# A change to a kernel

A Trainium2 kernel in raw Bass. Each change is traced through the code before it is run; then its result is given, and at the end why.

## The inputs

From the reference program:

~~~python
kernel_name = 'mk_flamingo_gated_d4_seqx_r8_f1e2d4'
~~~

The reference program's inputs, by name, type and shape:

~~~text
x: float32 [8, 128, 256]
ctx_2048: float32 [8, 128, 256]
mask_BxS2_ff1: float32 [8, 128]
g_xattn: float32 [4]
g_ffn: float32 [4]
L0_xattn_wq: float32 [256, 256]
L0_xattn_bq: float32 [256]
L0_xattn_wkv: float32 [512, 256]
L0_xattn_bkv: float32 [512]
L0_xattn_wp: float32 [256, 256]
L0_xattn_bp: float32 [256]
L0_ffn_W_router: float32 [256, 8]
L0_ffn_W_gate: float32 [256, 688]
L0_ffn_W_up: float32 [256, 688]
L0_ffn_W_down: float32 [688, 256]
L0_ffn_sA_gate: float32 [256, 8]
L0_ffn_sB_gate: float32 [8, 688]
L0_ffn_sA_up: float32 [256, 8]
L0_ffn_sB_up: float32 [8, 688]
L0_ffn_sA_down: float32 [688, 8]
L0_ffn_sB_down: float32 [8, 256]
L0_ffn_A_gate: float32 [8, 256, 8]
L0_ffn_B_gate: float32 [8, 8, 688]
L0_ffn_A_up: float32 [8, 256, 8]
L0_ffn_B_up: float32 [8, 8, 688]
L0_ffn_A_down: float32 [8, 688, 8]
L0_ffn_B_down: float32 [8, 8, 256]
L0_ffn_expert_bias: float32 [8]
L1_xattn_Wq: float32 [256, 256]
L1_xattn_bq: float32 [256]
L1_xattn_Wkv: float32 [256, 512]
L1_xattn_bkv: float32 [512]
L1_xattn_Wp: float32 [256, 256]
L1_xattn_bp: float32 [256]
L1_ffn_w1: float32 [704, 256]
L1_ffn_w2: float32 [704, 256]
L1_ffn_w3: float32 [256, 704]
L2_ffn_gate_w: float32 [16, 256]
L2_ffn_w_gate: float32 [16, 256, 176]
L2_ffn_w_up: float32 [16, 256, 176]
L2_ffn_w_down: float32 [16, 176, 256]
L2_ffn_ws_gate: float32 [256, 352]
L2_ffn_ws_up: float32 [256, 352]
L2_ffn_ws_down: float32 [352, 256]
L3_xattn_Wq: float32 [256, 256]
L3_xattn_bq: float32 [256]
L3_xattn_Wk: float32 [256, 256]
L3_xattn_bk: float32 [256]
L3_xattn_Wv: float32 [256, 256]
L3_xattn_bv: float32 [256]
L3_xattn_Wqf: float32 [64, 16]
L3_xattn_Wkf: float32 [64, 16]
L3_xattn_Wo: float32 [256, 256]
L3_xattn_bo: float32 [256]
L3_ffn_weight: float32 [256, 256]
L3_ffn_scale: float32 [256]
L3_ffn_expert_masks: float32 [32, 256, 256]
L3_ffn_router_w: float32 [32, 256]
~~~

## The kernel

This version passes the check below. Parts that the changes do not touch are left out, as marked.

~~~python
from contextlib import ExitStack
import concourse.bass as bass
from concourse import mybir
ALU = mybir.AluOpType
ACT = mybir.ActivationFunctionType
AX = mybir.AxisListType
F32 = mybir.dt.float32
BF16 = mybir.dt.bfloat16
FP16 = mybir.dt.float16
I32 = mybir.dt.int32
P = 128
NB = 8
S = 128
D = 256
DC = D // P
T = NB * S
# ... lines 17 to 22 stand in the diff
Q_MIN = 1e-8
E0, R0, F0 = 8, 8, 688
# ... lines 25 to 28 left out
E2, I2, CAP, IS2 = 16, 176, 128, 352
IH = I2 // 2
SLOTS = E2 * CAP
FD = 64
E3 = 32
# ... lines 34 to 38 left out
class Ring:
    def __init__(self, banks, full, evacuated):
        self.banks, self.full, self.evacuated = banks, full, evacuated
        self.filled = self.taken = 0
    def claim(self, pe, ahead=0):
        n = self.filled + ahead
        if n >= len(self.banks):
            pe.wait_ge(self.evacuated, n - len(self.banks) + 1)
        return self.banks[n % len(self.banks)]
    def fill(self, last_matmul):
        last_matmul.then_inc(self.full, 1)
        self.filled += 1
        return self.filled
    def take(self, eng):
        eng.wait_ge(self.full, self.taken + 1)
        self.taken += 1
        return self.banks[(self.taken - 1) % len(self.banks)]
    def release(self, last_read):
        last_read.then_inc(self.evacuated, 1)
        return self.taken
# ... lines 59 to 70 left out
        self.ap, self.at = ap, 0
    def tile(self, shape, dt=F32):
        n = 1
        for d in shape:
            n *= d
        size = (n * (4 if dt in (F32, I32) else 2) + 3) // 4
        v = self.ap[:, self.at:self.at + size]
        self.at += size
        assert self.at <= self.ap.shape[1], (self.at, self.ap.shape)
        if dt != F32:
            v = v.bitcast(dt)
        if len(shape) > 1:
            names = [f"d{i}" for i in range(len(shape))]
            v = v.rearrange(f"p ({' '.join(names)}) -> p {' '.join(names)}",
                            **{k: d for k, d in zip(names[1:], shape[1:])})
        return v
def bc(ap, shape):
    return ap.to_broadcast(shape)
def build(nc, A, out):
    ctx = ExitStack()
    with ctx:
        sems = {}
        def sig(name):
            if name not in sems:
                sems[name] = ctx.enter_context(nc.semaphore(name))
            return sems[name]
        def sb(name, shape, dt=F32):
            return ctx.enter_context(nc.sbuf_tensor(name, [P] + shape, dt))[...]
# ... lines 99 to 104 stand in the diff
        X = sb("X", [NB, D])
        xn = sb("xn", [NB, D])
# ... lines 107 to 113 stand in the diff
        identf = sb("identf", [P])
# ... lines 115 to 119 left out
        mask8 = sb("mask8", [8])
# ... lines 121 to 128 left out
        gates_raw = sb("gates_raw", [8])
# ... lines 130 to 134 left out
        q8 = sb("q8", [3, NB])
        am = sb("am", [P])
        qs = sb("qs", [P])
        qr = sb("qr", [P])
# ... lines 139 to 145 left out
        wfn = sb("wfn", [2, P])
# ... lines 147 to 156 left out
        w_q0, w_kv0, w_p0 = a.tile([DC, D]), a.tile([2 * DC, D]), a.tile([DC, D])
        wqT, wkT, wvT, wpT = [a.tile([DC, D]) for _ in range(4)]
        bq0, bk0 = a.tile([DC]), a.tile([DC])
        a.at = 6144
# ... lines 161 to 172 stand in the diff
        lt12 = a.tile([6 * D])
        sqk, invk = a.tile([NB, D]), a.tile([NB, D])
        a = Arena(weights)
        W1q, W1kv, W1p = a.tile([DC, D]), a.tile([DC, 2 * D]), a.tile([DC, D])
# ... lines 177 to 179 left out
        bv2, sv = a.tile([DC]), a.tile([DC])
# ... lines 181 to 183 left out
        a.at = 6208
        KT_odd = a.tile([NB, H // 2, P], BF16)
        k_stacks += [a.tile([H, 4, HD], BF16) for _ in range(3)]
        a.at = 10304
# ... lines 188 to 191 left out
        a.at = 12288
        QT, PE1 = a.tile([NB, H // 2, P], BF16), a.tile([2, T])
        a.at = 18928
        KT = [a.tile([NB, H // 2, P], BF16), KT_odd]
        a.at = 18928
# ... lines 197 to 211 left out
        a.at = 8576
# ... lines 213 to 216 left out
        a.at = 8576
# ... lines 218 to 224 left out
        gw, gwT = a.tile([D]), a.tile([DC, E2])
# ... lines 226 to 229 left out
        key_mask = a.tile([NB])
        rw, rwT = a.tile([D]), a.tile([DC, E3])
        w3n3, scale_row = a.tile([DC, D]), a.tile([D])
# ... lines 233 to 252 left out
        def norm_dve(dve, l, add, between=lambda t: None):
            for t in range(NB + 2):
                if t < NB:
                    done = add(t)
# ... lines 257 to 278 left out
        def keep_clock(pe, unread, times):
            columns = unread.shape[1]
            n = P if columns % P == 0 else columns // 2
            for _ in range(times):
                pe.matmul(unread.rearrange("p (a n) -> p a n", n=n), identh, bc(identh[:, 0:n].unsqueeze(1), [P, columns // n, n]),
                          start=True, stop=True)
        def tokens_T_pe(pe, src, ready, value, waits=(0, 0, 0, 0)):
# ... lines 286 to 288 left out
        def half_T_pe(pe, src, ready, value, g, waits=(0, 0, 0, 0)):
            for c in range(DC):
                bank = ring_a.claim(pe)
                for k in range(4):
                    if c == 0 and waits[k]:
                        keep_clock(pe, ring_a.claim(pe, 1), waits[k])
                    pe.wait_ge(ready, value(4 * g + k))
                    mm = pe.transpose(bank[:, k * P:(k + 1) * P],
                                      src[:, 4 * g + k, c * P:(c + 1) * P], identf)
                ids["xT", g] = ring_a.fill(mm)
# ... lines 299 to 312 left out
        def half_T_act(act, dst, g):
            for c in range(DC):
                bank = ring_a.take(act)
                ring_a.release(act.activation(dst[:, c, g * HALF:(g + 1) * HALF], bank, ACT.Copy))
        def tokens_T_act(act, dst, scale=None):
# ... lines 318 to 335 left out
        def qdq_dve(dve, step, tiles, scratch, ready, wait_tile):
            n = len(tiles)
            large, size, inv = (q8[:, i, 0:n] for i in range(3))
            for i, v in enumerate(tiles):
                wait_tile(i)
                step(dve.tensor_reduce(large[:, i:i + 1], v, AX.X, ALU.max, apply_absolute_value=True))
            step.wait()
            step(dve.tensor_scalar(size, large, 1.0 / 127.0, Q_MIN, ALU.mult, ALU.max))
            step.wait()
            step(dve.reciprocal(inv, size))
            step.wait()
            first = step.n
            for i, v in enumerate(tiles):
                step(dve.tensor_scalar(scratch[i], v, inv[:, i:i + 1], MAGIC, ALU.mult, ALU.add))
            for i, v in enumerate(tiles):
                step.wait(first + i + 1)
                dve.tensor_scalar(v, scratch[i], MAGIC, size[:, i:i + 1], ALU.subtract, ALU.mult).then_inc(ready, 1)
# ... lines 353 to 424 left out
        def down_pe(pe, w, cuts, lora=None, waits=0):
            for t in range(NB):
                if t == NB - 1:
                    keep_clock(pe, ring_a.claim(pe), waits)
# ... lines 429 to 449 left out
        def consts_pool(pool):
# ... lines 451 to 453 left out
            step(pool.affine_select(out=identf, in_=identf, compare_op=ALU.not_equal, fill=1.0, base=0,
                                    pattern=[[-1, P]], channel_multiplier=1))
# ... lines 456 to 462 stand in the diff
                step(pool.affine_select(out=v, in_=v, compare_op=ALU.not_equal, fill=1.0, base=0,
# ... lines 464 to 478 left out
            step(pool.iota(slot0, pattern=[[CAP, E2]], base=0, channel_multiplier=0,
                           allow_small_or_imprecise_dtypes=True))
            step(pool.iota(trash, pattern=[[2 * P, NB]], base=SLOTS, channel_multiplier=2,
# ... lines 482 to 488 stand in the diff
            for i in range(2):
# ... lines 490 to 496 stand in the diff
                half_T_pe(pe, cx, sig(f"cx{g}_loaded"), lambda t: 16, g)
# ... lines 498 to 502 left out
            def heads(w, x):
                for o in range(DC):
                    for g in range(2):
                        bank = ring_a.claim(pe)
                        for c in range(DC):
                            mm = pe.matmul(bank, w[:, c, o * P:(o + 1) * P], x[:, c, g * HALF:(g + 1) * HALF],
                                           start=(c == 0), stop=(c == DC - 1))
                        n = ring_a.fill(mm)
                return n
            ids["kT0"] = heads(wkT, cT)
            pe.wait_ge(sig("consts"), N_CONSTS)
            pe.wait_ge(sig("biases_split"), 1)
            for t in range(NB):
                bank = ring_a.claim(pe)
# ... lines 517 to 561 stand in the diff
            pe.wait_ge(ring_a.evacuated, ids["xT", 1])
            pe.wait_ge(sig("biases_split"), 2)
            project_pe(pe, wpT, "L0_xattn_bp")
        def xa0_act(act):
# ... lines 566 to 619 stand in the diff
            qdq_dve(dve, step, [xn[:, t, :] for t in range(NB)], [tmp[:, t, :] for t in range(NB)], sig("xq_ready"),
# ... lines 621 to 623 left out
            def scale_out(b, large0):
                size, inv = (q8[:, i, b:b + 1] for i in (1, 2))
                step.wait(large0)
                step(dve.tensor_scalar(size, q8[:, 0, b:b + 1], 1.0 / 127.0, Q_MIN, ALU.mult, ALU.max))
                step.wait()
                step(dve.reciprocal(inv, size))
                step.wait()
            def round_out(b):
                step(dve.tensor_scalar(tmp[:, b, :], xn[:, b, :], q8[:, 2, b:b + 1], MAGIC, ALU.mult, ALU.add))
# ... lines 633 to 666 stand in the diff
            norm_dve(dve, 1, add_to_x(dve, 0))
        CUTS0 = chunks(F0)
        def ff0_pe(pe):
# ... lines 670 to 674 left out
            pe.wait_ge(ring_a.evacuated, ids["xT", 1])
# ... lines 676 to 709 left out
            pe.wait_ge(ring_v.evacuated, z)
# ... lines 711 to 717 stand in the diff
            ring_a.release(act.activation(small[:, 0:NB * E0], bank[:, 0:NB * E0], ACT.Sigmoid))
# ... lines 719 to 725 left out
        def ff0_dve(dve, step):
# ... lines 727 to 750 left out
            dve.tensor_copy(w72[:, :, 1:, :], bc(sel.unsqueeze(3), [P, NB, E0, R0])).then_inc(sig("w72_ready"), 1)
# ... lines 752 to 835 left out
        inv = qr[:, 0:H]
# ... lines 837 to 1023 left out
            def step(j, c0):
                m, c = trails(j, c0, LAG_TURN)
                if m is not None and by_tensor(c):
                    wait_turn_pe(act, j, c)
                    act.activation(pt1(c, 1).rearrange("p s k q -> p (s k q)"), turn_bank, ACT.Copy).then_inc(sig("y1_copied"), 1)
                m, c = trails(j, c0, LAG_SPREAD)
                if m is not None and c % H == H - 1:
                    t = row_tile(j, c)
                    wait_step(act, "sums1_spread", t)
                    wait_step(act, "o1_read", t + -1)
                    act.activation(scale1.rearrange("p c q -> p (c q)"), psum[:, TURN_BANK, 0:DC * P], ACT.Copy)                       .then_inc(sig("scale1_ready"), 1)
                n, c = trails(j, c0, 0)
                if n is None:
                    return
                if isinstance(j, int) and c == LATE_AT["repeat"]:
                    repeat(LATE_PAIR)
                wait_step(act, "m1_ready", n)
                wait_step(act, "y1_ready", n + -3)
                act.activation(pe1(c), psum[:, score_banks(c), :].rearrange("p a b -> p (a b)"), ACT.Exp,
                               scale=-1.0, bias=am[:, bass.ds(n, 1)], accum_out=qs[:, bass.ds(n, 1)]).then_inc(sig("p1_ready"), 1)
# ... lines 1044 to 1457 left out
        def xa2_act(act):
# ... lines 1459 to 1479 left out
            for p in range(2 * STEPS2):
# ... lines 1481 to 1484 left out
                at = pair_banks(p)
# ... lines 1486 to 1494 left out
        def xa2_dve(dve, step):
# ... lines 1496 to 1503 left out
            def add(b):
# ... lines 1505 to 1511 left out
                dve.tensor_tensor(X[:, b, :], X[:, b, :], share, ALU.add).then_inc(sig("x2_added"), 1)
# ... lines 1513 to 1519 left out
        probs2, left2, hot2a, hot2b, scr2, place2 = (rout2(i) for i in range(6))
        col2 = [small[:, 6 * N2 + i * NB:6 * N2 + (i + 1) * NB] for i in range(16)]
        sel2 = route2[:, 0:N2 // 2].bitcast(BF16).rearrange("p (t e) -> p t e", e=E2)
        slots = [[route2[:, N2 // 2 + (2 * k + i) * NB:N2 // 2 + (2 * k + i + 1) * NB].bitcast(I32) for i in range(2)]
# ... lines 1524 to 1530 stand in the diff
            ring_a.fill(mm)
# ... lines 1532 to 1538 stand in the diff
            for t in range(NB):
                for u in range(t + 1):
                    mm = pe.matmul(bank[:, t * E2:(t + 1) * E2], tri if u == t else onesb, sel2[:, u, :],
# ... lines 1542 to 1578 left out
        def ff2_act(act):
            bank = ring_a.take(act)
# ... lines 1581 to 1587 stand in the diff
                if e >= 2:
                    act.wait_ge(ring_v.evacuated, ids["expert", 1, e - 2])
                ring_a.release(act.activation(sge[0:IH, e % 2, :, :].rearrange("p a b -> p (a b)"), bank[0:IH, 0:2 * P], ACT.Silu))
            for e in range(E2 + 2):
                if e < E2:
                    bank = ring_a.take(act)
                    if e >= 2:
                        act.wait_ge(ring_v.full, ids["expert", 1, e - 2])
# ... lines 1596 to 1604 left out
        def ff2_dve(dve, step):
# ... lines 1606 to 1608 left out
            shape = [P, NB, E2]
# ... lines 1610 to 1616 stand in the diff
            step.wait()
            step(dve.tensor_tensor(probs2, probs2, bc(m.unsqueeze(2), shape), ALU.mult))
# ... lines 1619 to 1675 left out
        def ff2_pool(pool):
            consts3_pool(pool)
            pool.wait_ge(sig("moe_in_zeroed"), 32)
            for k in range(2):
                pool.wait_ge(sig("routed"), 3 * (k + 1))
                for t in range(NB):
                    pool.indirect_dma_start(moe_in[:, :], bass.IndirectOffsetOnAxis(ap=slots[k][0][:, t:t + 1], axis=0),
                                            xn[:, t, :], None).then_inc(sig("scattered"), 16)
            for i in range(4):
                pool.wait_ge(sig(f"eo{i}_stored"), 16 * (E2 // 4))
# ... lines 1686 to 1694 left out
        def loads_ff2(sp):
            sp.wait_ge(sig("zeros_ready"), 1)
            zeros = xT.rearrange("p c (a n) -> p (c a) n", n=D)
            for i in range(2):
# ... lines 1699 to 1705 stand in the diff
            load(sp, Wsd[:, 0:full, :], A["L2_ffn_ws_down"][0:full * P, :].rearrange("(c p) n -> p c n", p=P), "shared_loaded")
            load(sp, Wsd[0:IS2 - full * P, full, :], A["L2_ffn_ws_down"][full * P:IS2, :], "shared_loaded")
            loads3(sp)
        def ff2_sp(sp):
# ... lines 1710 to 1717 left out
            for i in range(E2 // 4):
                if i == 3:
                    sp.wait_ge(ring_v.full, ids["shared_done"])
                load(sp, bnat[i], moe_in[i * 4 * P:(i + 1) * 4 * P, :].rearrange("(e p) n -> p e n", p=P),
                     f"bnat{i}_loaded")
            for e in range(E2):
# ... lines 1724 to 1729 stand in the diff
        def turn_masks_sp(sp, ep):
            sp.wait_ge(sig("wm_ready"), 2 * ep + 2)
            pair = WT[:, 2 * ep:2 * ep + 2, :, :].rearrange("p e c (o q) -> p (e c o) q", q=P)
            sp.dma_start_transpose(pair, wm[:, ep % WM_PAIRS, :, :, :, :].rearrange("p c k o n -> p (c k o n)"))\
# ... lines 1734 to 1743 stand in the diff
            ring_v.fill(mm)
            pe.wait_ge(ring_a.evacuated, n)
            def heads(i, x, at):
                for o in range(DC):
                    for g in range(2):
                        bank = ring_a.claim(pe)
                        for c in range(DC):
                            mm = pe.matmul(bank, w3T4[:, i, c, o * P:(o + 1) * P], x[:, c, g * HALF:(g + 1) * HALF],
                                           start=(c == 0), stop=(c == DC - 1))
                        ids[at] = ring_a.fill(mm)
# ... lines 1754 to 1761 left out
            def keys(b):
                banks = [ring_a.claim(pe, i) for i in range(2)]
# ... lines 1764 to 1819 left out
        def xa3_act(act):
# ... lines 1821 to 1827 stand in the diff
                for o in range(DC):
                    for g in range(2):
# ... lines 1830 to 1836 stand in the diff
                ring_a.release(act.activation(vaug[:, t, :, 0:HD], bank[:, 0:D].rearrange("p (h d) -> p h d", h=H), ACT.Identity,
                                              scale=key_mask[:, t:t + 1]))
            for b in range(NB):
# ... lines 1840 to 1843 left out
                if b >= 2:
                    act.wait_ge(ring_v.full, ids["kv", b - 2])
# ... lines 1846 to 1855 left out
        def masks_pool(pool, e0, e1):
            pool.wait_ge(sig("wq3_ready"), 1)
            for e in range(e0, e1):
# ... lines 1859 to 1862 left out
                pool.tensor_tensor(wm[:, ep % WM_PAIRS, :, k, :, :],
                                   mk[:, e % 6, :, :].rearrange("p o (c n) -> p c o n", c=DC),
                                   w3n3.rearrange("p o (c n) -> p c o n", c=DC), ALU.mult).then_inc(sig("wm_ready"), 1)
        def xa3_pool(pool):
            masks_pool(pool, 4, E3)
# ... lines 1868 to 1874 stand in the diff
            dve.wait_ge(sig("wq3_ready"), 1)
# ... lines 1876 to 1885 left out
        def xa3_dve(dve, step):
            for t in range(NB):
                bank = ring_v.take(dve)
                o = bank[:, 0:H * HA].rearrange("p (h d) -> p h d", h=H)
                den, inv = am[:, t * H:(t + 1) * H], qr[:, t * H:(t + 1) * H]
# ... lines 1891 to 1894 left out
                ring_v.release(dve.tensor_tensor(xn[:, t, :].rearrange("p (h d) -> p h d", h=H), o[:, :, 0:HD],
# ... lines 1896 to 1912 stand in the diff
                    sp.wait_ge(sig("wm_ready"), e - 5)
# ... lines 1914 to 1921 left out
        WALK = NB + EP3 - 1
        N_WALK = WALK + 1
        probs3 = small[:, 0:N3].rearrange("p (t e) -> p t e", e=E3)
        scr3 = small[:, N3:2 * N3].rearrange("p (t e) -> p t e", e=E3)
# ... lines 1926 to 1944 left out
        over_tiles, finished = a.tile([NB, EP3], BF16), a.tile([NB], I32)
# ... lines 1946 to 1952 stand in the diff
            ring_a.fill(mm)
            mm = tokens_logits_pe(pe, 7, rwT, E3, 3)
# ... lines 1955 to 1968 left out
            for g in range(2):
                for i, x in enumerate(xnat):
                    banks = [ring_a.claim(pe)]
                    if ring_a.filled + 1 >= len(ring_a.banks):
                        pe.wait_ge(ring_a.evacuated, ring_a.filled + 2 - len(ring_a.banks))
# ... lines 1974 to 1998 left out
        def ff3_act(act):
            bank = ring_a.take(act)
# ... lines 2001 to 2007 stand in the diff
                        bank = ring_a.take(act)
                        at = (i * DC + c) * T + g * HALF
# ... lines 2010 to 2012 left out
            for i in range(NB):
                done = act.value_load(finished[0:1, i:i + 1], min_val=1, max_val=ring_v.taken + WALK)
                act.wait_ge(ring_v.evacuated, done)
                act.activation(acc3[:, i, :], acc3[:, i, :], ACT.Identity, scale=meta_sorted[:, i, 1:2]).then_inc(sig("weighted"), 1)
        def ff3_dve(dve, step):
            shape = [P, NB, E3]
            split = sig("x_split")
            for g in range(2):
# ... lines 2021 to 2024 left out
                dve.scalar_tensor_tensor(rest, x, X_SCALE, first, ALU.mult, ALU.subtract).then_inc(split, 1)
# ... lines 2026 to 2037 left out
            dve.tensor_tensor(hot3, bc(code3.unsqueeze(2), shape), order, ALU.is_equal).then_inc(sig("hot_ready"), 1)
            by_expert3 = [P, E3, NB]
            step(dve.tensor_tensor(above3, bc(code3.unsqueeze(1), by_expert3), bc(desc.unsqueeze(2), by_expert3), ALU.is_gt))
# ... lines 2041 to 2047 stand in the diff
            step.wait()
# ... lines 2049 to 2076 left out
            dve.tensor_scalar(pair_of_i, pair_of, 1.0, float(DC * 2 * D), ALU.subtract, ALU.mult).then_inc(sig("walk_ready"), 1)
# ... lines 2078 to 2102 left out
            step(dve.tensor_reduce(members[:, 1, :], here_odd, AX.X, ALU.add))
            step.wait()
# ... lines 2105 to 2111 stand in the diff
                if j % 8 == 0:
                    dve.load(regs, tile_of_i[0:1, j:j + 8])
                at = dve.snap(regs[j % 8], min_val=0, max_val=(NB - 1) * P)
# ... lines 2115 to 2124 left out
        def consts3_pool(pool):
            done = sig("consts3")
# ... lines 2127 to 2129 left out
            pool.iota(places, pattern=[[P, NB]], base=0, channel_multiplier=1, **exact).then_inc(done, 1)
            pool.wait_ge(done, 1)
            pool.tensor_copy(meta.bitcast(I32)[:, :, 0], places).then_inc(done, 1)
            pool.iota(tiles3, pattern=[[1, NB]], base=0, channel_multiplier=0, **exact).then_inc(done, 1)
            pool.iota(pairs3, pattern=[[1, EP3]], base=0, channel_multiplier=0, **exact).then_inc(done, 1)
            pool.iota(steps3, pattern=[[1, N_WALK]], base=1, channel_multiplier=0, **exact).then_inc(done, 1)
        def count_pool(pool):
            pool.wait_ge(ring_v.full, ids["kv", NB - 1])
            pool.iota(count_to, pattern=[[1, T]], base=0, channel_multiplier=0,
                      allow_small_or_imprecise_dtypes=True).then_inc(sig("consts3"), 1)
        def ff3_pool(pool):
            pool.wait_ge(sig("meta_ready"), 2)
            for t in range(NB):
# ... lines 2143 to 2149 stand in the diff
                pool.tensor_tensor(acc3[:, i, :], acc3[:, i, :], scale_row, ALU.mult).then_inc(sig("y_ready"), 1)
# ... lines 2151 to 2153 left out
        def load(eng, dst, src, name):
            eng.dma_start(dst, src).then_inc(sig(name), 16)
        def load_column(eng, dst, src, name):
            eng.dma_start(dst, src, allow_slow_non_contiguous=True).then_inc(sig(name), 16)
        def loads0(sp):
# ... lines 2159 to 2162 left out
            for i, src in enumerate((A["L0_xattn_bkv"][D:2 * D], A["L1_xattn_bkv"][0:D])):
                load(sp, bias_left[:, i * D:(i + 1) * D], src.partition_broadcast(3), "first_biases_loaded")
# ... lines 2165 to 2180 stand in the diff
            load(sp, Wd[:, 0:full, :], A["L0_ffn_W_down"][0:full * P, :].rearrange("(c p) n -> p c n", p=P), "ff0_loaded")
            load(sp, Wd[0:F0 - full * P, full, :], A["L0_ffn_W_down"][full * P:F0, :], "ff0_loaded")
# ... lines 2183 to 2250 left out
~~~

## The check

Each version is built for the chip and then run in the instruction-level simulator with its race detector on. The run must end, and the outputs must be finite and agree with the reference within bounds. A version can fail by a data race, a semaphore race, a deadlock, NaN or inf, wrong values, a read of memory that it has not written, or a refusal by the build. The simulator fills memory that was never written with NaN and refuses most reads of bytes that still belong to an earlier tile.

## Change 1, to the kernel above

~~~diff
--- before.py
+++ after.py
@@ -17,6 +17,8 @@
 H = 16
 HD = D // H
 HA = HD + 1
+WIDE = 32
+PAD_V = WIDE - HA
 HALF = T // 2
 MAGIC = 1.5 * 2.0 ** 23
 LN_EPS = 1e-5
@@ -99,6 +101,7 @@
         psum = ctx.enter_context(nc.psum_tensor("psum", [P, 8, 512], F32))[...]
         ring_a = Ring([psum[:, i, :] for i in range(4)], sig("act_bank_full"), sig("act_bank_evacuated"))
         ring_v = Ring([psum[:, i, :] for i in range(4, 8)], sig("dve_bank_full"), sig("dve_bank_evacuated"))
+        ring_t = Ring([psum[:, i, :] for i in (2, 3)], sig("turned0_full"), sig("turned0_copied"))
         ring_p = Ring([psum[:, i, :] for i in (4, 5, 0, 1, 2, 3)], sig("token_bank_full"), sig("token_bank_evacuated"))
         ids = {}
         x_done = {}
@@ -107,7 +110,8 @@
         xT = sb("xT", [DC, T])
         cx = sb("cx", [NB, D])
         cT = sb("cT", [DC, T])
-        vaug = sb("vaug", [NB, H, HA])
+        vaug_flat = sb("vaug", [NB * H * HA + PAD_V])
+        vaug = vaug_flat[:, 0:NB * H * HA].rearrange("p (t h d) -> p t h d", h=H, d=HA)
         hT = sb("hT", [6, T])
         tmp = hT[:, 4:6, :].rearrange("p a (b d) -> p (a b) d", d=D)
         sg = sb("sg", [2, HALF])
@@ -161,12 +165,15 @@
         Wr, ebias = a.tile([DC, E0]), a.tile([E0])
         a = Arena(arena)
         qT0, kT0 = a.tile([DC, T]), a.tile([DC, T])
-        kBD0 = a.tile([2, DC, H // DC, S])
+        kBD0 = a.tile([2, DC, 4, S])
+        mask4 = a.tile([4])
         SH = a.tile([4, 4, S])
         PT0 = a.tile([4, 4 * S])
         Wg, Wu, Wd = a.tile([DC, F0]), a.tile([DC, F0]), a.tile([6, D])
         Ag, Au, Ad = a.tile([DC, LR]), a.tile([DC, LR]), a.tile([6, LR])
         Bg, Bu, Bd = a.tile([F0]), a.tile([F0]), a.tile([D])
+        a.at = 20976
+        OT0 = a.tile([2, 4 * S])
         a = Arena(arena)
         w72, w72T = a.tile([NB, E0 + 1, R0]), a.tile([T])
         zg, zu, zd = a.tile([T]), a.tile([T]), a.tile([T])
@@ -456,7 +463,7 @@
             pool.memset(xT, 0.0).then_inc(sig("zeros_ready"), 1)
             for v, x in ((identb, 0.0), (identh, 0.0), (onesf, 1.0), (onesb, 1.0), (tri, 1.0), (mask8, 1.0),
                          (pairm, 0.0), (neg_half, -0.5), (m1024, -1024.0),
-                         (vaug[:, :, :, HD:HA], 1.0)):
+                         (vaug[:, :, :, HD:HA], 1.0), (vaug_flat[:, NB * H * HA:], 0.0)):
                 step(pool.memset(v, x))
             step.wait()
             for v in (identb, identh):
@@ -482,7 +489,7 @@
                            allow_small_or_imprecise_dtypes=True))
             step.wait()
         N_IDENTITY = 2
-        N_CONSTS = 11 + 3 + 2 + 6
+        N_CONSTS = 11 + 4 + 2 + 6
         def consts_dve(dve, step):
             dve.wait_ge(sig("consts"), N_CONSTS)
             step(dve.tensor_copy(blk16, bc(mask8.unsqueeze(2), [P, 8, 16])))
@@ -490,7 +497,9 @@
                 step(dve.tensor_reduce(par[:, i:i + 1], mask8[:, i::2], AX.X, ALU.add))
             step.wait()
         STEPS0 = NB * 4
-        LAG_T0, LAG_V0 = 2, 3
+        LAG_T0, LAG_V0, LAG_C0, LAG_O0 = 2, 3, 4, 5
+        def out0(b):
+            return psum[:, b % 2, :]
         def xa0_pe(pe):
             pe.wait_ge(sig("consts"), N_IDENTITY)
             for g in range(2):
@@ -517,45 +526,56 @@
                 for c in range(DC):
                     pe.matmul(bank[:, 0:D], cT[:, c, t * P:(t + 1) * P], wvT[:, c, :], start=(c == 0), stop=False)
                 ring_a.fill(add_bias_pe(pe, bank, "L0_xattn_bv"))
-            pe.wait_ge(sig("wq_ready"), DC)
+            pe.wait_ge(sig("w0_ready"), DC)
             weight_T_pe(pe, w_q0)
-            pe.wait_ge(sig("wp_ready"), DC)
+            pe.wait_ge(sig("w0_ready"), 2 * DC)
             weight_T_pe(pe, w_p0)
-            pe.wait_ge(sig("wkv1_loaded"), 16)
+            pe.wait_ge(sig("kv1_loaded"), 32)
             keys1_pe(pe, 0, 6)
             n = tokens_T_pe(pe, xn, sig("xq_ready"), lambda t: t + 1)
             pe.wait_ge(ring_a.evacuated, n)
             n = heads(wqT, xT)
             pe.wait_ge(ring_a.evacuated, n)
-            for n in range(STEPS0 + LAG_V0):
-                if n < STEPS0:
+            for n in range(STEPS0 + LAG_O0):
+                if n < STEPS0 and n % 2 == 0:
                     b, i = divmod(n, 4)
                     pe.wait_ge(sig("kbd_ready"), 2 * b + i // 2 + 1)
-                    bank = ring_v.claim(pe)
-                    ids["s0", n] = ring_v.fill(pe.matmul(
-                        bank, qT0[:, i // 2, b * S:(b + 1) * S],
-                        kBD0[:, b % 2, i // 2, 4 * (i % 2):4 * (i % 2) + 4, :].rearrange("p h k -> p (h k)"), start=True, stop=True))
+                    if n >= LAG_V0:
+                        pe.wait_ge(sig("p0_ready"), n - LAG_V0 + 1)
+                    banks = ring_v.claim(pe), ring_v.claim(pe, 1)
+                    for k in range(2):
+                        ids["s0", n + k] = ring_v.fill(pe.matmul(
+                            banks[k], qT0[64 * k:64 * k + 64, i // 2, b * S:(b + 1) * S],
+                            kBD0[64 * k:64 * k + 64, b % 2, i // 2, :, :].rearrange("p h k -> p (h k)"), start=True, stop=True))
+                b, i = divmod(n - LAG_O0, 4)
+                if b >= 0 and i == 3:
+                    pe.wait_ge(sig("out0_copied"), b + 1)
+                    for j in range(4):
+                        mm = pe.transpose(out0(b)[:, j * P:(j + 1) * P], OT0[:, b % 2, j * S:(j + 1) * S], identf)
+                    mm.then_inc(sig("out0_turned"), 1)
                 m = n - LAG_T0
                 if 0 <= m < STEPS0:
-                    bank = ring_a.claim(pe)
+                    bank = ring_t.claim(pe)
                     keep_clock(pe, bank, {0: 2}.get(m, 0))
                     pe.wait_ge(sig("p0_ready"), m + 1)
                     for j in range(4):
                         mm = pe.transpose(bank[:, j * S:(j + 1) * S], SH[:, m % 4, j, :], identf)
-                    ids["t0", m] = ring_a.fill(mm)
+                    ids["t0", m] = ring_t.fill(mm)
                 m = n - LAG_V0
-                if m >= 0:
+                if 0 <= m < STEPS0:
                     b, i = divmod(m, 4)
-                    if m == STEPS0 - 2:
+                    if i == 0 and b >= 2:
+                        pe.wait_ge(sig("out0_read"), b - 1)
+                    keep_clock(pe, out0(b), {0: 4}.get(m, 0))
+                    pe.wait_ge(ring_t.evacuated, ids["t0", m])
+                    for j in range(4):
+                        at = (b * H + 4 * i + j) * HA
+                        mm = pe.matmul(out0(b)[WIDE * j:WIDE * (j + 1), i * S:(i + 1) * S], vaug_flat[:, at:at + WIDE],
+                                       PT0[:, m % 4, j * S:(j + 1) * S], start=True, stop=True)
+                    mm.then_inc(sig("v0_done"), 1)
+                    if m == STEPS0 - 1:
+                        half_T_pe(pe, xn, sig("oq_ready"), lambda t: t + 1, 0)
                         keys1_pe(pe, 6, 7)
-                    bank = ring_v.claim(pe)
-                    keep_clock(pe, bank, {0: 4, STEPS0 - 3: 3}.get(m, 0))
-                    pe.wait_ge(ring_a.evacuated, ids["t0", m])
-                    for j in range(4):
-                        mm = pe.matmul(bank[:, j * HA:(j + 1) * HA], PT0[:, m % 4, j * S:(j + 1) * S], vaug[:, b, 4 * i + j, :],
-                                       start=True, stop=True)
-                    ids["v0", m] = ring_v.fill(mm)
-            half_T_pe(pe, xn, sig("oq_ready"), lambda t: t + 1, 0)
             keys1_pe(pe, 7, NB)
             half_T_pe(pe, xn, sig("oq_ready"), lambda t: t + 1, 1)
             keep_clock(pe, ring_a.claim(pe), 2)
@@ -566,54 +586,67 @@
             tokens_T_act(act, cT)
             for dst in (wkT, wvT):
                 weight_T_act(act, dst)
-            act.wait_ge(sig("b0_loaded"), 32)
-            def heads(dst, bias):
+            act.wait_ge(sig("small0_loaded"), 64)
+            def heads(dst, bias, scale=1.0):
                 for o in range(DC):
                     for g in range(2):
                         bank = ring_a.take(act)
-                        ring_a.release(act.activation(dst[:, o, g * HALF:(g + 1) * HALF], bank, ACT.Identity, bias=bias[:, o:o + 1]))
+                        ring_a.release(act.activation(dst[:, o, g * HALF:(g + 1) * HALF], bank, ACT.Identity, bias=bias[:, o:o + 1],
+                                                      scale=scale))
             heads(kT0, bk0)
             act.wait_ge(sig("consts"), N_CONSTS)
             for t in range(NB):
                 bank = ring_a.take(act)
                 ring_a.release(act.activation(vaug[:, t, :, 0:HD], bank[:, 0:D].rearrange("p (h d) -> p h d", h=H), ACT.Copy))
-            act.wait_ge(sig("gates_loaded"), 32)
+            act.wait_ge(sig("small0_loaded"), 64)
             act.activation(gates, gates_raw, ACT.Tanh).then_inc(sig("gates_ready"), 1)
             for dst in (wqT, wpT):
                 weight_T_act(act, dst)
             keys1_act(act, 0, 6)
             act.wait_ge(sig("moe_in_zeroed"), 32)
             tokens_T_act(act, xT)
-            heads(qT0, bq0)
-            for n in range(STEPS0 + LAG_T0):
+            act.wait_ge(sig("bq0_scaled"), 1)
+            heads(qT0, bq0, HD ** -0.5)
+            for n in range(STEPS0 + LAG_C0):
+                b, i = divmod(n - LAG_C0, 4)
+                if b >= 0 and i == 3:
+                    act.wait_ge(sig("v0_done"), 4 * b + 4)
+                    if b >= 2:
+                        act.wait_ge(sig("out0_turned"), b - 1)
+                    act.activation(OT0[:, b % 2, :], out0(b), ACT.Copy).then_inc(sig("out0_copied"), 1)
+                m = n - LAG_T0
+                if 0 <= m < STEPS0:
+                    if m >= 4:
+                        act.wait_ge(sig("v0_done"), m - 3)
+                    bank = ring_t.take(act)
+                    ring_t.release(act.activation(PT0[:, m % 4, :], bank, ACT.Copy))
                 if n < STEPS0:
                     act.wait_ge(ring_v.evacuated, ids["s0", n])
                     p = SH[:, n % 4, :, :]
-                    act.activation(p, p, ACT.Exp, scale=HD ** -0.5).then_inc(sig("p0_ready"), 1)
-                m = n - LAG_T0
-                if m >= 0:
-                    if m >= 4:
-                        act.wait_ge(ring_v.full, ids["v0", m - 4])
-                    bank = ring_a.take(act)
-                    ring_a.release(act.activation(PT0[:, m % 4, :], bank, ACT.Copy))
+                    act.activation(p[:, 3, :], ring_v.banks[(ids["s0", n] - 1) % 4][:, 3 * S:], ACT.Exp, bias=am[:, 4 * n + 3:4 * n + 4])
+                    act.activation(p[:, 0:3, :], p[:, 0:3, :], ACT.Exp).then_inc(sig("p0_ready"), 1)
+            half_T_act(act, xT, 0)
             keys1_act(act, 6, 7)
-            half_T_act(act, xT, 0)
             keys1_act(act, 7, NB)
             half_T_act(act, xT, 1)
         def xa0_pool(pool):
+            pool.wait_ge(sig("b0_loaded"), 32)
+            pool.tensor_scalar(bq0, bq0, HD ** -0.5, None, ALU.mult).then_inc(sig("bq0_scaled"), 1)
             pool.wait_ge(ring_a.evacuated, ids["kT0"])
             pool.wait_ge(sig("xq_ready"), NB)
+            pool.tensor_tensor(mask4, mask8[:, 0:4], mask8[:, 4:8], ALU.add).then_inc(sig("mask4_ready"), 1)
+            pool.wait_ge(sig("mask4_ready"), 1)
             for b in range(NB):
                 for c in range(DC):
                     if b >= 2:
                         pool.wait_ge(ring_v.full, ids["s0", 4 * (b - 2) + 3])
-                    pool.tensor_tensor(kBD0[:, b % 2, c, :, :], bc(kT0[:, c, b * S:(b + 1) * S].unsqueeze(1), [P, 8, S]),
-                                       bc(mask8.unsqueeze(2), [P, 8, S]), ALU.mult).then_inc(sig("kbd_ready"), 1)
+                    pool.tensor_tensor(kBD0[:, b % 2, c, :, :], bc(kT0[:, c, b * S:(b + 1) * S].unsqueeze(1), [P, 4, S]),
+                                       bc(mask4.unsqueeze(2), [P, 4, S]), ALU.mult).then_inc(sig("kbd_ready"), 1)
         def xa0_dve(dve, step):
             biases_dve(dve, step, 0, FIRST_BIASES)
             dve.wait_ge(sig("w0_loaded"), 16 * 2)
-            for w, ready in ((w_q0, "wq_ready"), (w_p0, "wp_ready")):
-                qdq_dve(dve, step, [w[:, o, :] for o in range(DC)], [tmp[:, o, :] for o in range(DC)], sig(ready),
+            for w in (w_q0, w_p0):
+                qdq_dve(dve, step, [w[:, o, :] for o in range(DC)], [tmp[:, o, :] for o in range(DC)], sig("w0_ready"),
                         lambda i: None)
             dve.wait_ge(sig("x_loaded"), 16)
             norm_dve(dve, 0, lambda t: (sig("x_loaded"), 16))
@@ -633,34 +666,32 @@
                 step.wait()
                 dve.tensor_scalar(xn[:, b, :], tmp[:, b, :], MAGIC, q8[:, 1, b:b + 1], ALU.subtract, ALU.mult)\
                    .then_inc(sig("oq_ready"), 1)
-            for n in range(STEPS0 + LAG_V0):
+            for n in range(STEPS0 + LAG_O0):
                 if n < STEPS0:
+                    dve.wait_ge(ring_v.full, ids["s0", n | 1])
                     bank = ring_v.take(dve)
                     s = bank.rearrange("p (j k) -> p j k", j=4)
                     mx = am[:, 4 * n:4 * n + 4]
-                    step(dve.tensor_reduce(mx, s, AX.X, ALU.max))
+                    step(dve.tensor_reduce(mx, s, AX.X, ALU.max, negate=True))
                     step.wait()
                     if n >= 4:
-                        dve.wait_ge(ring_a.full, ids["t0", n - 4])
-                    ring_v.release(dve.tensor_tensor(SH[:, n % 4, :, :], s, bc(mx.unsqueeze(2), [P, 4, S]), ALU.subtract))
-                m = n - LAG_V0
-                if m >= 0:
-                    b, i = divmod(m, 4)
-                    bank = ring_v.take(dve)
-                    o = bank[:, 0:4 * HA].rearrange("p (h d) -> p h d", h=4)
-                    inv = qr[:, 4 * m:4 * m + 4]
+                        dve.wait_ge(ring_t.full, ids["t0", n - 4])
+                    ring_v.release(dve.tensor_tensor(SH[:, n % 4, 0:3, :], s[:, 0:3, :], bc(mx[:, 0:3].unsqueeze(2), [P, 3, S]), ALU.add))
+                b, i = divmod(n - LAG_O0, 4)
+                if b >= 0 and i == 3:
+                    dve.wait_ge(sig("out0_turned"), b + 1)
+                    o = out0(b).rearrange("p (h d) -> p h d", d=WIDE)
+                    inv = qr[:, H * b:H * (b + 1)]
                     step(dve.reciprocal(inv, o[:, :, HD]))
                     step.wait()
-                    done = ring_v.release(dve.tensor_tensor(
-                        xn[:, b, 4 * HD * i:4 * HD * (i + 1)].rearrange("p (h d) -> p h d", h=4), o[:, :, 0:HD],
-                        bc(inv.unsqueeze(2), [P, 4, HD]), ALU.mult))
-                    if i == 3:
-                        dve.wait_ge(ring_v.evacuated, done)
-                        large0 = step(dve.tensor_reduce(q8[:, 0, b:b + 1], xn[:, b, :], AX.X, ALU.max, apply_absolute_value=True))
-                    elif i == 0 and b >= 1:
-                        scale_out(b - 1, large0)
-                    elif i == 1 and b >= 1:
-                        round_out(b - 1)
+                    dve.tensor_tensor(xn[:, b, :].rearrange("p (h d) -> p h d", h=H), o[:, :, 0:HD],
+                                      bc(inv.unsqueeze(2), [P, H, HD]), ALU.mult).then_inc(sig("out0_read"), 1)
+                    dve.wait_ge(sig("out0_read"), b + 1)
+                    large0 = step(dve.tensor_reduce(q8[:, 0, b:b + 1], xn[:, b, :], AX.X, ALU.max, apply_absolute_value=True))
+                elif b >= 1 and i == 0:
+                    scale_out(b - 1, large0)
+                elif b >= 1 and i == 1:
+                    round_out(b - 1)
             scale_out(NB - 1, large0)
             round_out(NB - 1)
             dve.wait_ge(sig("gates_ready"), 1)
@@ -711,7 +742,7 @@
             down_pe(pe, Wd, CUTS0, (zd, Bd))
         def ff0_act(act):
             half_T_act(act, xT, 0)
-            act.wait_ge(sig("bv1_loaded"), 16)
+            act.wait_ge(sig("kv1_loaded"), 32)
             values1_act(act, 0)
             half_T_act(act, xT, 1)
             bank = ring_a.take(act)
@@ -1524,7 +1555,7 @@
                  for k in range(2)]
         wsel = [route2[:, N2 // 2 + (4 + k) * NB:N2 // 2 + (5 + k) * NB] for k in range(2)]
         def ff2_pe(pe):
-            pe.wait_ge(sig("gw_loaded"), 16)
+            pe.wait_ge(sig("shared_loaded"), 16 * 5)
             bank = ring_a.claim(pe)
             for c in range(DC):
                 mm = pe.transpose(bank[:, c * E2:(c + 1) * E2], gw[0:E2, c * P:(c + 1) * P], identf[0:E2, 0:E2])
@@ -1532,7 +1563,7 @@
             mm = tokens_logits_pe(pe, 5, gwT, E2, 0, (0, 6, 2, 4), 1)
             ids["logits2"] = ring_v.fill(mm)
             pe.wait_ge(sig("o2_read"), NB)
-            pe.wait_ge(sig("shared_loaded"), 16 * 4)
+            pe.wait_ge(sig("shared_loaded"), 16 * 5)
             hidden_pe(pe, Wsg, Wsu, CUTS2, end=1)
             pe.wait_ge(sig("sel_ready"), 1)
             bank = ring_v.claim(pe)
@@ -1581,7 +1612,7 @@
             ring_a.release(act.activation(gwT.rearrange("p c e -> p (c e)"), bank[:, 0:DC * E2], ACT.Copy))
             tokens_T_act(act, xT)
             act.wait_ge(ring_v.evacuated, ids["logits2"])
-            act.activation(probs2, probs2, ACT.Exp).then_inc(sig("exp2_ready"), 1)
+            act.activation(probs2, probs2, ACT.Exp).then_inc(sig("route_exp_ready"), 1)
             hidden_act(act, CUTS2, ACT.Silu, ids["up", 5])
             def gated(e):
                 bank = ring_a.take(act)
@@ -1610,7 +1641,7 @@
             step(dve.tensor_reduce(m, lg, AX.X, ALU.max))
             step.wait()
             ring_v.release(dve.tensor_tensor(probs2, lg, bc(m.unsqueeze(2), shape), ALU.subtract))
-            dve.wait_ge(sig("exp2_ready"), 1)
+            dve.wait_ge(sig("route_exp_ready"), 1)
             step(dve.tensor_reduce(md, probs2, AX.X, ALU.add))
             step.wait()
             step(dve.reciprocal(m, md))
@@ -1699,7 +1730,7 @@
                 load(sp, moe_in[i * T:(i + 1) * T, :].rearrange("(a p) n -> p a n", p=P), zeros, "moe_in_zeroed")
         def loads_ff2_weights(sp):
             sp.wait_ge(*x_done[NB - 1, 3])
-            load(sp, gw[0:E2, :], A["L2_ffn_gate_w"], "gw_loaded")
+            load(sp, gw[0:E2, :], A["L2_ffn_gate_w"], "shared_loaded")
             load(sp, Wsg, A["L2_ffn_ws_gate"].rearrange("(c p) n -> p c n", p=P), "shared_loaded")
             load(sp, Wsu, A["L2_ffn_ws_up"].rearrange("(c p) n -> p c n", p=P), "shared_loaded")
             full = IS2 // P
@@ -1724,6 +1755,7 @@
                 sp.wait_ge(ring_a.evacuated, ids["expert_out", e])
                 load(sp, moe_out[e * P:(e + 1) * P, :], eo[:, e % 4, :], f"eo{e % 4}_stored")
         PAIRS3 = E3 // 2
+        L3_LOADS = 1 + 4 + 2 * (H // DC) + 2 + 3
         WM_PAIRS = 4
         def wm_turned(ep):
             return sig(f"wm{ep % WM_PAIRS}_turned"), 16 * (ep // WM_PAIRS + 1)
@@ -1734,10 +1766,10 @@
               .then_inc(wm_turned(ep)[0], 16)
         ROWS64 = [0, 2, 1, 3, 4, 6, 5, 7]
         def xa3_pe(pe):
-            pe.wait_ge(sig("xa3_loaded"), 16 * 4)
+            pe.wait_ge(sig("l3_loaded"), 16 * L3_LOADS)
             for w in (w3q, w3k, w3v, w3o):
                 n = weight_T_pe(pe, w)
-            pe.wait_ge(sig("wf_loaded"), 32 * H // DC)
+            pe.wait_ge(sig("l3_loaded"), 16 * L3_LOADS)
             bank = ring_v.claim(pe)
             for i in range(2):
                 mm = pe.transpose(bank[:, i * FD:(i + 1) * FD], wfn[0:FD, i, :], identf[0:FD, 0:FD])
@@ -1821,7 +1853,7 @@
             act.wait_ge(ring_v.full, ids["shared_done"])
             for i in range(4):
                 weight_T_act(act, w3T4[:, i, :, :])
-            act.wait_ge(sig("b3_loaded"), 32)
+            act.wait_ge(sig("l3_loaded"), 16 * L3_LOADS)
             for i in range(4):
                 act.wait_ge(sig(f"eo{i}_stored"), 16 * (E2 // 4))
             def heads(dst, bias):
@@ -1830,7 +1862,7 @@
                         bank = ring_a.take(act)
                         ring_a.release(act.activation(dst[:, o, g * HALF:(g + 1) * HALF], bank, ACT.Identity, bias=bias[:, o:o + 1]))
             heads(kT3, bk2)
-            act.wait_ge(sig("key_mask_loaded"), 16)
+            act.wait_ge(sig("l3_loaded"), 16 * L3_LOADS)
             act.activation(vaug[:, :, :, HD], bc(key_mask.unsqueeze(2), [P, NB, H]), ACT.Copy).then_inc(sig("mask_ready"), 1)
             for t in range(NB):
                 bank = ring_a.take(act)
@@ -1868,7 +1900,7 @@
             count_pool(pool)
         def keys3_dve(dve, step):
             low = sg[:, 0, :].rearrange("p (c n) -> p c n", c=DC)
-            dve.wait_ge(sig("w3n_loaded"), 16)
+            dve.wait_ge(sig("l3_loaded"), 16 * L3_LOADS)
             step(dve.tensor_scalar(low, w3n3, -0.25, None, ALU.is_lt))
             step.wait()
             dve.scalar_tensor_tensor(w3n3, w3n3, 0.25, low, ALU.is_gt, ALU.subtract).then_inc(sig("wq3_ready"), 1)
@@ -1896,17 +1928,17 @@
                                                  bc(inv.unsqueeze(2), [P, H, HD]), ALU.mult))
             norm_dve(dve, 7, add_to_x(dve, 6))
         def loads3(sp):
-            load(sp, w3n3, A["L3_ffn_weight"].rearrange("(c p) n -> p c n", p=P), "w3n_loaded")
+            load(sp, w3n3, A["L3_ffn_weight"].rearrange("(c p) n -> p c n", p=P), "l3_loaded")
             for dst, name in ((w3q, "Wq"), (w3k, "Wk"), (w3v, "Wv"), (w3o, "Wo")):
-                load(sp, dst, A["L3_xattn_" + name].rearrange("(c p) n -> p c n", p=P), "xa3_loaded")
+                load(sp, dst, A["L3_xattn_" + name].rearrange("(c p) n -> p c n", p=P), "l3_loaded")
             for i, name in enumerate(("Wqf", "Wkf")):
                 for h in range(H // DC):
-                    load(sp, wfn[0:FD, i, h * HD:(h + 1) * HD], A["L3_xattn_" + name], "wf_loaded")
+                    load(sp, wfn[0:FD, i, h * HD:(h + 1) * HD], A["L3_xattn_" + name], "l3_loaded")
             for dst, name in ((bq2, "bq"), (bk2, "bk")):
-                load_column(sp, dst, A["L3_xattn_" + name].rearrange("(c p) -> p c", p=P), "b3_loaded")
-            load_column(sp, key_mask, A["mask_BxS2_ff1"].rearrange("b n -> n b"), "key_mask_loaded")
-            load(sp, rw[0:E3, :], A["L3_ffn_router_w"], "rw_loaded")
-            load(sp, scale_row, A["L3_ffn_scale"].partition_broadcast(P), "scale_loaded")
+                load_column(sp, dst, A["L3_xattn_" + name].rearrange("(c p) -> p c", p=P), "l3_loaded")
+            load_column(sp, key_mask, A["mask_BxS2_ff1"].rearrange("b n -> n b"), "l3_loaded")
+            load(sp, rw[0:E3, :], A["L3_ffn_router_w"], "l3_loaded")
+            load(sp, scale_row, A["L3_ffn_scale"].partition_broadcast(P), "l3_loaded")
         def load_masks(sp):
             for e in range(E3):
                 if e >= 6:
@@ -1946,7 +1978,7 @@
         meta_rows = nc.dram_tensor("meta_rows", (T, 2), F32)
         out_rows = out.rearrange("b s d -> (b s) d")
         def ff3_pe(pe):
-            pe.wait_ge(sig("rw_loaded"), 16)
+            pe.wait_ge(sig("l3_loaded"), 16 * L3_LOADS)
             bank = ring_a.claim(pe)
             for c in range(DC):
                 mm = pe.transpose(bank[:, c * E3:(c + 1) * E3], rw[0:E3, c * P:(c + 1) * P], identf[0:E3, 0:E3])
@@ -2001,7 +2033,7 @@
             ring_a.release(act.activation(rwT.rearrange("p c e -> p (c e)"), bank[:, 0:DC * E3], ACT.Copy))
             tokens_T_act(act, xT)
             act.wait_ge(ring_v.evacuated, ids["logits3"])
-            act.activation(scr3, probs3, ACT.Exp).then_inc(sig("exp3_ready"), 1)
+            act.activation(scr3, probs3, ACT.Exp).then_inc(sig("route_exp_ready"), 1)
             for g in range(2):
                 for i in range(2):
                     for c in range(DC):
@@ -2041,7 +2073,7 @@
             step.wait()
             with nc.allow_low_precision(reason="whole numbers up to 8"):
                 dve.tensor_reduce(counts3, above3, AX.X, ALU.add).then_inc(sig("counts_ready"), 1)
-            dve.wait_ge(sig("exp3_ready"), 1)
+            dve.wait_ge(sig("route_exp_ready"), 2)
             step(dve.tensor_reduce(total3, scr3, AX.X, ALU.add))
             step.wait()
             step(dve.reciprocal(weight3, total3))
@@ -2105,7 +2137,7 @@
             step(dve.tensor_reduce(members[:, 0, :], here, AX.X, ALU.add))
             step.wait()
             dve.wait_ge(sig("acc3_zeroed"), 1)
-            dve.wait_ge(sig("scale_loaded"), 16)
+            dve.wait_ge(sig("l3_loaded"), 16 * L3_LOADS)
             dve.wait_ge(sig("walk_ready"), 2)
             regs = [dve.alloc_register(f"sum_at{j}") for j in range(8)]
             for j in range(WALK):
@@ -2143,7 +2175,7 @@
                 pool.indirect_dma_start(meta_rows[:, :], bass.IndirectOffsetOnAxis(ap=slot_rows3[:, t:t + 1], axis=0),
                                         meta[:, t, :], None).then_inc(sig("meta_scattered"), 16)
             pool.wait_ge(sig("meta_loaded"), 16)
-            pool.wait_ge(sig("scale_loaded"), 16)
+            pool.wait_ge(sig("l3_loaded"), 16 * L3_LOADS)
             pool.wait_ge(sig("stored"), 16 * NB)
             for i in range(NB):
                 pool.wait_ge(sig("weighted"), i + 1)
@@ -2165,16 +2197,16 @@
             load(sp, X, A["x"].rearrange("b s d -> s b d"), "x_loaded")
             for dst, name in ((w_q0, "L0_xattn_wq"), (w_p0, "L0_xattn_wp")):
                 load(sp, dst, A[name].rearrange("(c p) n -> p c n", p=P), "w0_loaded")
-            load(sp, gates_raw[:, 0:4], A["g_xattn"].partition_broadcast(P), "gates_loaded")
-            load(sp, gates_raw[:, 4:8], A["g_ffn"].partition_broadcast(P), "gates_loaded")
+            load(sp, gates_raw[:, 0:4], A["g_xattn"].partition_broadcast(P), "small0_loaded")
+            load(sp, gates_raw[:, 4:8], A["g_ffn"].partition_broadcast(P), "small0_loaded")
             for dst, src in ((bq0, A["L0_xattn_bq"]), (bk0, A["L0_xattn_bkv"][0:D])):
-                load_column(sp, dst, src.rearrange("(c p) -> p c", p=P), "b0_loaded")
+                load_column(sp, dst, src.rearrange("(c p) -> p c", p=P), "small0_loaded")
             for i, name in list(enumerate(BIASES))[FIRST_BIASES:]:
                 load(sp, bias_left[:, i * D:(i + 1) * D], A[name].partition_broadcast(3), "biases_loaded")
             loads_ff2(sp)
             sp.wait_ge(ring_a.full, ids["wkv0_turned"])
-            load(sp, W1kv, A["L1_xattn_Wkv"].rearrange("(c p) n -> p c n", p=P), "wkv1_loaded")
-            load_column(sp, bv2, A["L1_xattn_bkv"][D:2 * D].rearrange("(c p) -> p c", p=P), "bv1_loaded")
+            load(sp, W1kv, A["L1_xattn_Wkv"].rearrange("(c p) n -> p c n", p=P), "kv1_loaded")
+            load_column(sp, bv2, A["L1_xattn_bkv"][D:2 * D].rearrange("(c p) -> p c", p=P), "kv1_loaded")
             full = F0 // P
             for dst, name in ((Wg, "L0_ffn_W_gate"), (Wu, "L0_ffn_W_up")):
                 load(sp, dst, A[name].rearrange("(c p) n -> p c n", p=P), "ff0_loaded")
~~~

### Trace

1. The hunks in order.
   - Constants: `WIDE = 32`, `PAD_V = 15`.
   - Rings: new `ring_t` on PSUM banks 2 and 3, with semaphores `turned0_full` and `turned0_copied`.
   - `vaug`: becomes a view of `vaug_flat`, 15 words longer.
   - Arena: `kBD0` halves, `mask4` is new, `OT0` sits at word 20976.
   - Constants on Pool: one more memset, `N_CONSTS` +1.
   - `xa0_pe`: 64-row score matmuls, value matmuls into `out0` (banks 0 and 1), a turn back, and `w0_ready` and `kv1_loaded` renamed.
   - `xa0_act`: `small0_loaded` 64, `bq0_scaled`, scaled query heads, `OT0` copies, Exp split in two.
   - `xa0_pool`: a wait on `b0_loaded`, scaling of `bq0`, `mask4`.
   - `xa0_dve`: `w0_ready`, negated maxima, one read of `out0` per batch.
   - ff0 through ff3: merged names `kv1_loaded`, `shared_loaded`, `route_exp_ready`, `l3_loaded`.
   - `loads0`: gates and L0 biases raise `small0_loaded`; `W1kv` and `bv2` raise `kv1_loaded`.

2. Constants. The memset tuple had one `vaug` entry and now has two, so the list grows by one instruction. `N_CONSTS` goes from 11 + 3 + 2 + 6 = 22 to 23. The pad is words 2176 to 2190 of `vaug_flat`. The last value read starts at (7·16+15)·17 = 2159 and takes 32 words, ending at 2191, exactly the tensor's end. Both ends are covered.

3. Weight semaphore. `qdq_dve` raises its `ready` once per tile, so `w_q0` gives 1 and 2, then `w_p0` gives 3 and 4. PE waits for 2 and then for `2 * DC` = 4. VectorE is strict FIFO and the second pair follows the first; the value 2 cannot be met by `w_p0`. This closes.

4. Merged load counts.
   - `shared_loaded`: `gw`, `Wsg`, `Wsu` and two `Wsd` pieces make 5, and the waits ask for 16·5.
   - `l3_loaded`: `w3n3` 1, four weights, 2·8 `wfn` pieces, two biases, then `key_mask`, `rw`, `scale_row`; 1+4+16+2+3 = 26, which is `L3_LOADS`.
   - `kv1_loaded`: two loads, 32.
   - `small0_loaded`: two gates and two bias columns, 4·16 = 64, as both ACT waits ask.
   Each wait asks for the full sum, which the Trainium skill's DMA page ("DMA: Bandwidth & Descriptors") requires before the data counts as landed, since an intermediate value says nothing of which bytes have arrived.

5. `route_exp_ready`: ACT raises it once in ff2 and once in ff3, and DVE waits for 1 and then 2. The ff3 Exp follows the ff2 wait through `ring_v.evacuated`. It closes on the counts.

6. The new Pool head: `pool.wait_ge(sig("b0_loaded"), 32)` followed by `pool.tensor_scalar(bq0, bq0, HD ** -0.5, None, ALU.mult).then_inc(sig("bq0_scaled"), 1)`. Who raises `b0_loaded`? Before the change, `load_column(sp, dst, src..., "b0_loaded")` ran for `bq0` and `bk0`, giving 32. The diff removes that line and writes `"small0_loaded"` in its place. `sig(name)` creates a semaphore by name on first use, so `sig("b0_loaded")` builds without complaint, as a semaphore of its own that starts at 0 and is not an alias of `small0_loaded`.

7. Could an unchanged, unprinted line still raise it? In the passing version ACT waited for exactly 32, the sum of the two bias columns, and used `bk0` right after. An additional 16 or 32 from elsewhere would have let that wait pass before `bk0` was loaded. The name belongs to those two loads only, so after the change its value stays 0.

8. Consequence. Pool stops at its first `xa0_pool` instruction. `bq0_scaled` stays 0. ACT goes through `wkT`, `wvT`, the key heads, values, gates, `wqT`, `wpT`, `keys1_act(act, 0, 6)` and `tokens_T_act(act, xT)`, and then stands at `act.wait_ge(sig("bq0_scaled"), 1)`. PE issues the query heads into `ring_a`: four banks, (o, g) = (0,0), (0,1), (1,0), (1,1). After that `pe.wait_ge(ring_a.evacuated, n)` needs ACT to read them, and ACT does not. `kbd_ready` also stays 0, so even without ACT the first score matmul would not start. DVE waits on `ring_v.full` for `ids["s0", 1]`. All four compute engines stand, with no path that raises `b0_loaded`.

9. Operands of the new instructions, in case the build refuses first. The score matmul takes both operands at partitions 0 to 63 or 64 to 127, and each writes 512 fp32 columns, one bank. The value matmul has M = 32 and writes partitions 32j to 32j+31, an allowed column tile, with 128 columns. The Pool operands `bq0`, `mask8`, `mask4` and `kBD0` are all in SBUF. ACT and DVE write `SH`, `OT0` and `xn` as fp32 in SBUF. DVE's two-input ops have at most one PSUM tensor. No refusal shows.

10. Rotation of the new loop. `n` = 0 claims banks 4 and 5 and `n` = 2 claims 6 and 7; `n` = 4 waits for evacuations. `kBD0` with `b` = 2 waits on `ids["s0", 3]`. `SH[:, n % 4]` is rewritten after `ids["t0", n - 4]`, and `PT0` slot `m % 4` after `v0_done` reaches m − 3. At `m` = 15 `half_T_pe` claims `ring_a` banks while `out0(7)` is bank 1; which bank the ring gives depends on fill counts in left-out lines. Any fault here lies behind the stall and is never reached.

11. Memory moves. `Wg` shifts down from word 12288 to 10244, since `kBD0` loses 2048 words and `mask4` takes 4. `OT0` covers 20976 to 21999. What else lives there, and the waits before `Wg` loads, stand partly in left-out lines, so a race is possible but not shown. A race met before step 8 would need such an unseen overlap.

12. Weighing. The orphaned wait on `b0_loaded` is certain on every schedule and lies before attention starts, so it ranks above the unproved bank and arena overlaps. The forecast is a deadlock: Pool waits for ever on `b0_loaded`, and ACT, PE and DVE wait behind it.

Verdict before the run: it deadlocks (chance of passing: 2 in 100).

### Result

The version deadlocked.

~~~text
DeadlockException: Deadlock detected!
simulate(): machine quiescent with 6 timeline(s) still parked — deadlock:
  The program has branches, so an instruction said to be still to come may never run.
  Core 0: PL is stuck at I-10077 (TensorScalarPtr, kernel.py:634): b0_loaded (Sem235) is 0 and must be >= 32. Nothing found on this core adds to it.
  Core 0: ACT is stuck at I-8407 (EventSemaphore, just before kernel.py:594): bq0_scaled (Sem226) is 0 and must be >= 1. PL I-10077 (TensorScalarPtr, kernel.py:634) would add 1, but PL is stuck at it.
  Core 0: PE is stuck at I-230 (EventSemaphore, just before kernel.py:547): act_bank_evacuated (Sem101) is 30 and must be >= 34. ACT I-8408 (Activation, kernel.py:594) would add 1, but comes 1 instruction after I-8407, where ACT is stuck; 209 more instructions would add to it.
  Core 0: SP is stuck at I-11042 (DMACopy, kernel.py:2187): dve_bank_evacuated (Sem103) is 0 and must be >= 40. DVE I-5579 (TensorTensor, kernel.py:679) would add 1, but comes 2 instructions after I-5576, where DVE is stuck; 171 more instructions would add to it.
  Core 0: DVE is stuck at I-5576 (EventSemaphore, just before kernel.py:675): dve_bank_full (Sem102) is 0 and must be >= 2. PE I-231 (Matmult, kernel.py:547) would add 1, but comes 1 instruction after I-230, where PE is stuck; 171 more instructions would add to it.
~~~

## Trying a fix

Step 6 found it: PL's `b0_loaded` is 0, needs 32; the bias loads raise `small0_loaded`, four loads, 64. Step 10's doubt is also mended: `act_bank_evacuated` 34 puts `keys1_pe` (likely one bank per tile) on banks 0 and 1, whose `out0` reads PE never awaits.

~~~diff
--- before.py
+++ after.py
@@ -576,5 +576,7 @@
                     if m == STEPS0 - 1:
                         half_T_pe(pe, xn, sig("oq_ready"), lambda t: t + 1, 0)
+                        pe.wait_ge(sig("out0_read"), NB - 1)
                         keys1_pe(pe, 6, 7)
+            pe.wait_ge(sig("out0_read"), NB)
             keys1_pe(pe, 7, NB)
             half_T_pe(pe, xn, sig("oq_ready"), lambda t: t + 1, 1)
@@ -631,5 +633,5 @@
             half_T_act(act, xT, 1)
         def xa0_pool(pool):
-            pool.wait_ge(sig("b0_loaded"), 32)
+            pool.wait_ge(sig("small0_loaded"), 64)
             pool.tensor_scalar(bq0, bq0, HD ** -0.5, None, ALU.mult).then_inc(sig("bq0_scaled"), 1)
             pool.wait_ge(ring_a.evacuated, ids["kT0"])
~~~

Pool now waits for the full sum of the four small loads, so `bq0_scaled` is raised and attention starts. `half_T_pe` takes banks 2 and 3, the next fills banks 0 and 1; the two waits on `out0_read` order these after DVE's reads of batches 6 and 7. PE has already issued the turns those reads need, so no cycle forms. The remaining risk is `OT0` at word 20976, inside `KT`'s range if the arenas coincide, and left-out users of renamed semaphores. Chance of passing: 66 in 100.

The patched version failed with a data race.

~~~text
RaceCondition: Single-core race (core 0)
WRITE(arena) without proper synchronization with prior op WRITE(arena) that updates ff0_loaded to 16, but this WRITE only waited on ff0_loaded >= 0. The prior op is SDMA packets on HWDGE queue of SP (qSPDynamicHW) engines 0,1,2,3,4,5,6,7,8,9,10,11,12,13,14,15 (#21 on engine 0).
Prior Instruction I-11017 :  SP DMACopy out=[dt.float32@arena_set+10244:[[23040, 128], [688, 2], [1, 688]]] in=[dt.float32@in_L0_ffn_W_gate_set:[[688, 128], [88064, 2], [1, 688]]] queue=qSPDynamicHW mode=Copy oob_is_err=True cce_op=AluOpType.bypass single_packet=False ant_dge_precooked=True  update:S[ff0_loaded]+=16
Current Instruction I-10134 :  PL Memset out=[dt.bfloat16@arena_set+20656:[[46080, 128], [64, 16], [1, 16]]] mode=Const constant=0  update:S[k1_padded]++1
~~~

### A second try, on top of the first

The first fault is gone: the deadlock has cleared, and an arena fault that it hid now shows. SP's load of `Wg` writes words 10244 to 11619. Pool's memset starts at bf16 element 20656, word 10328. That is element 48 of the stack that `k_stacks` gains at 10304, its fourth quarter; three such stacks of 512 words end at 11840. Before the change 4096 + 4096 + 2048 + 2048 put `Wg` at 12288, clear of them. The halved `kBD0` with `mask4` moved it down by 2044, as step 11 counted. Pool waits for no count of `ff0_loaded`. A repair must put the ff0 weights back at 12288; a wait in Pool would not help, since the weights are still needed. `kBD0`, `SH` and `PT0` can stay compact, ending at 10244, below the stacks.

~~~diff
--- before.py
+++ after.py
@@ -170,4 +170,5 @@
         SH = a.tile([4, 4, S])
         PT0 = a.tile([4, 4 * S])
+        a.at = 12288
         Wg, Wu, Wd = a.tile([DC, F0]), a.tile([DC, F0]), a.tile([6, D])
         Ag, Au, Ad = a.tile([DC, LR]), a.tile([DC, LR]), a.tile([6, LR])
~~~

`Wg` and every ff0 tile after it return to the addresses of the passing version, so the loads no longer meet the stacks, and their end is unchanged. `OT0` keeps its own word 20976. Two risks remain: `OT0` lies inside `KT`'s 18928 to 23023, and `SH` and `PT0` now lie almost wholly under `KT_odd`. Both are safe only if the left-out writers come after attention, which is likely since `KT_odd` already shared words with `SH`. Chance of passing: 70 in 100.

The patched version passed the check.

The run confirms the three hunks together; the waits on `out0_read` were not tested alone and rest on the left-out `keys1_pe`, and the patched version was not run on a chip. "whose `out0` reads PE never awaits" is false before batch 6: `pe.wait_ge(sig("out0_read"), b - 1)` covers batches 0 to 5. "must put the ff0 weights back at 12288" is too strong: 11840 also clears these stacks. That `OT0` shares words with `KT`, and `SH` and `PT0` with `KT_odd`, also rests on left-out lines; the run met no race there. The patch cures, leaving 2044 words between `PT0` and `Wg` that the tiles laid out with them do not use.

## Why change 1 failed

Two rules decide the case. The first, from the code and the first message, is that a wait for a count above 0 on a semaphore with no increment never ends. `sig` creates a semaphore for any new name, so the build accepts a leftover one. Before the change the two bias columns raised the old name themselves. The new count still orders the scaling of `bq0` after the complete load.

The stall hid a second fault. Tiles that share arena words need an order between a write of one and every access of the other, and a tile's place follows from the sizes of all the tiles before it back to the last fixed offset set with `a.at = ...` or the start of the `Arena`. Before the change those sizes alone kept the ff0 weights clear of the key stacks, so no wait between the load and the memset was needed. Shrinking one tile took that protection away.

A chip would hang on the first fault too. The Trainium skill's page "Debugging Trainium Hangs" lists an unsatisfiable set of semaphore waits as a cause of hangs.

The trace in hindsight. The forecast of a deadlock was right. Step 6 decided it by asking who raises `b0_loaded`, and step 8 followed the chain to ACT, PE and DVE; it left out SP, which is parked too.

Step 10 is false in "At `m` = 15 `half_T_pe` claims `ring_a` banks". `STEPS0 = NB * 4` is 32, so the branch is met at m = 31; there the batch is 7, whose `out0` is bank 1 as the step says.

Step 7 rested on an inference about left-out lines that is too strong: a further increment ordered after ACT's wait could not have let that wait pass early. "Nothing found" settles that there is none. Step 11's doubt was borne out: the second run met a race on the words to which the change had moved `Wg`. The other party was partly in print, as the line `k_stacks += [a.tile([H, 4, HD], BF16) for _ in range(3)]` gives the size and, with `KT_odd` from 6208 to 10303, the place; the memset stands in left-out lines, and so does what puts these tiles in `arena`, since the last `a` printed before them is `Arena(weights)`.

Step 10's doubt over banks stays unsettled by a run, since every run that got past the stall had the waits on `out0_read`. The patched version orders these reads before the next fills.

To carry over. When a change merges or renames semaphores that are looked up by name, list every wait on each old name, those in newly added lines included, and find the instructions that still raise it to the count waited for, since a lookup that creates missing names turns a leftover into a hang. When a change resizes, adds or moves a tile in an arena, recount the place of every tile behind it, up to the next fixed offset, against the tiles that share those words; a hang can hide such a race.
